# A change to a kernel

A Trainium2 kernel in Tile. Each change is traced through the code before it is run; then its result is given, and at the end why.

## The inputs

The reference program's inputs, by name, type and shape:

~~~text
x: float32 [32, 64, 256]
cond_1024: float32 [32, 256]
L0_cond_W_q: float32 [256, 256]
L0_cond_b_q: float32 [256]
L0_cond_W_kv: float32 [256, 512]
L0_cond_b_kv: float32 [512]
L0_cond_no_op_k: float32 [1, 16, 1, 16]
L0_cond_no_op_v: float32 [1, 16, 1, 16]
L0_cond_W_proj: float32 [256, 256]
L0_cond_b_proj: float32 [256]
L0_ffn_router_w: float32 [256, 8]
L0_ffn_router_b: float32 [8]
L0_ffn_w1: float32 [8, 256, 1024]
L0_ffn_b1: float32 [8, 1024]
L0_ffn_w2: float32 [8, 1024, 256]
L0_ffn_b2: float32 [8, 256]
L1_cond_gate_w: float32 [768, 4]
L1_cond_gate_b: float32 [4]
L1_cond_time_w: float32 [256, 8]
L1_cond_time_b: float32 [8]
L1_cond_ew1: float32 [4, 256, 1024]
L1_cond_eb1: float32 [4, 1024]
L1_cond_ew2: float32 [4, 1024, 256]
L1_cond_eb2: float32 [4, 256]
L1_cond_sw1: float32 [256, 1024]
L1_cond_sb1: float32 [1024]
L1_cond_sw2: float32 [1024, 256]
L1_cond_sb2: float32 [256]
L1_ffn_Wr: float32 [256, 8]
L1_ffn_br: float32 [8]
L1_ffn_W1: float32 [8, 256, 1024]
L1_ffn_b1: float32 [8, 1024]
L1_ffn_W2: float32 [8, 1024, 256]
L1_ffn_b2: float32 [8, 256]
L2_cond_Wx: float32 [256, 256]
L2_cond_Wh: float32 [256, 256]
L2_cond_b: float32 [256]
L2_ffn_Wr: float32 [256, 8]
L2_ffn_W1: float32 [8, 256, 1024]
L2_ffn_b1: float32 [8, 1024]
L2_ffn_W2: float32 [8, 1024, 256]
L2_ffn_b2: float32 [8, 256]
L3_cond_w_q: float32 [256, 256]
L3_cond_b_q: float32 [256]
L3_cond_w_k: float32 [256, 256]
L3_cond_b_k: float32 [256]
L3_cond_w_v: float32 [256, 256]
L3_cond_b_v: float32 [256]
L3_cond_w_o: float32 [256, 256]
L3_cond_b_o: float32 [256]
L3_cond_w_f1: float32 [256, 1024]
L3_cond_b_f1: float32 [1024]
L3_cond_w_f2: float32 [1024, 256]
L3_cond_b_f2: float32 [256]
L3_cond_w_ada: float32 [256, 1536]
L3_cond_b_ada: float32 [1536]
L3_ffn_w_gate: float32 [704, 256]
L3_ffn_w_up: float32 [704, 256]
L3_ffn_w_down: float32 [256, 704]
~~~

## The kernel

This version passes the check below. Parts that the changes do not touch are left out, as marked.

~~~python
import math
from contextlib import ExitStack
import concourse.bass as bass
import concourse.tile as tile
from concourse import mybir
from concourse.masks import make_identity
from concourse._compat import with_exitstack
F32 = mybir.dt.float32
BF16 = mybir.dt.bfloat16
I32 = mybir.dt.int32
U32 = mybir.dt.uint32
AF = mybir.ActivationFunctionType
# ... lines 13 to 16 left out
P = 128
NB = 32
NS = 64
N = NB * NS
NT = N // P
D = 256
DC = D // P
FF = 1024
FC = FF // P
NE = 8
NH = 16
HD = 16
GT = 4
NG = NT // GT
DX = D + NE
GR = 256
# ... lines 33 to 39 left out
class Kernel:
    def __init__(self, ctx, tc, I, out):
        self.ctx, self.tc, self.nc, self.I, self.out = ctx, tc, tc.nc, I, out
# ... lines 43 to 47 left out
        self.dp = pool("tables", 1, space=DRAM)
        self.psa = pool("psum_a", 4, space=PSUM)
        self.psw = pool("psum_w", 2, space=PSUM)
    def bank(self):
        return self.psa.tile([P, 512], F32, name="bank", tag="bank")
# ... lines 53 to 60 left out
    def row_broadcast(self, pool, name, row, width, parts=P, tag=None, engine=None):
        t = pool.tile([parts, width], F32, name=name, tag=tag or name)
        (engine or self.nc.sync).dma_start(t, row.partition_broadcast(parts))
        return t
    def transposed(self, out, srcs):
        ps = self.bank()
# ... lines 67 to 84 left out
    def constants(self):
        nc, cp, I = self.nc, self.cp, self.I
        self.ident = cp.tile([P, P], F32, name="ident")
# ... lines 88 to 92 left out
        self.before = cp.tile([P, P], F32, name="before")
        nc.gpsimd.memset(self.before, 1.0)
        nc.gpsimd.affine_select(self.before, self.before, pattern=[[1, P]], compare_op=ALU.is_gt,
                                fill=0.0, base=0, channel_multiplier=-1)
# ... lines 97 to 110 left out
        iota = cp.tile([P, P], I32, name="iota_i")
        nc.gpsimd.iota(iota, pattern=[[1, P]], base=0, channel_multiplier=0)
        self.iota = cp.tile([P, P], F32, name="iota")
        nc.vector.tensor_copy(self.iota, iota)
        part = cp.tile([P, 1], I32, name="part_i")
        nc.gpsimd.iota(part, pattern=[[0, 1]], base=0, channel_multiplier=1)
        self.part = cp.tile([P, 1], F32, name="part")
# ... lines 118 to 120 left out
        self.bias = {}
        rows = {"a": [("L0_ffn_b1", 64), ("L1_ffn_b1", 64)],
                "b": [("L1_cond_eb1", 32), ("L1_cond_sb1", 8), ("L2_ffn_b1", 64), ("L3_cond_b_f1", 8)]}
        for key, parts in rows.items():
            n = sum(k for _, k in parts)
            r = cp.tile([P, P], F32, name=f"bias_rows_{key}")
            cols = cp.tile([P, P], F32, name=f"bias_cols_{key}")
            at = 0
# ... lines 129 to 144 left out
        ps = self.bank()
# ... lines 146 to 150 left out
    def softmax(self, pool, out, logits, shape, scale=None):
# ... lines 152 to 157 left out
        ex = pool.tile([p, n, k], F32, name="sm_exp")
# ... lines 159 to 179 left out
    def count_before(self, pool, flags, ne=NE):
        nc = self.nc
        ps = self.bank()
# ... lines 183 to 194 left out
    def slots(self, pool, sel, capacity, name):
# ... lines 196 to 225 left out
        ps = self.bank()
# ... lines 227 to 240 left out
        read = self.cp.tile([P, NE * nchunk], I32, name=f"{name}_read")
# ... lines 242 to 245 left out
        add = self.cp.tile([P, NE * nchunk], I32, name=f"{name}_add")
        nc.vector.tensor_copy(add, tok)
        return read, add, nchunk
    def gates(self, pool, CT, w, b, name):
        nc = self.nc
        wr = pool.tile([P, DC, NE], F32, name=f"{name}_w")
        nc.sync.dma_start(wr, w.rearrange("(c p) e -> p c e", p=P))
        ps = self.bank()
        for t in range(NT):
            for c in range(DC):
                nc.tensor.matmul(ps[:, t * NE:(t + 1) * NE], CT[:, c, t * P:(t + 1) * P], wr[:, c, :],
                                 start=(c == 0), stop=(c == DC - 1))
        logits = pool.tile([P, NT, NE], F32, name=f"{name}_l")
        src = ps[:, :NT * NE].rearrange("p (t e) -> p t e", e=NE)
        if b is None:
            nc.vector.tensor_copy(logits, src)
        else:
            br = self.row_broadcast(pool, f"{name}_b", b, NE)
            nc.vector.tensor_tensor(logits, src, br.unsqueeze(1).to_broadcast([P, NT, NE]), ALU.add)
        return logits
    def load_w1(self, src, engine=None):
        w = self.wp.tile([P, DC, FF], F32, name="w1", tag="w1")
        (engine or self.nc.sync).dma_start(w, src.rearrange("(c p) f -> p c f", p=P))
        return w
    def load_w2(self, src, engine=None):
        w = self.wp.tile([P, FC, D], F32, name="w2", tag="w2")
        (engine or self.nc.sync).dma_start(w, src.rearrange("(f p) d -> p f d", p=P))
        return w
    def hidden(self, pool, xT, w1, bias, func, cols):
        nc = self.nc
        h = pool.tile([P, FC, cols], F32, name="hidden", tag="hidden")
        for f in range(FC):
            ps = self.bank()
            for c in range(DC):
                nc.tensor.matmul(ps[:, :cols], w1[:, c, f * P:(f + 1) * P], xT[:, c, :],
                                 start=(c == 0), stop=(c == DC - 1))
            nc.scalar.activation(h[:, f, :cols], ps[:, :cols], func, bias=bias[:, f:f + 1])
        return h
    def project(self, h, w2, at, rows):
        ps = self.bank()
        for f in range(FC):
            self.nc.tensor.matmul(ps[:rows, :D], h[:, f, at:at + rows], w2[:, f, :],
                                  start=(f == 0), stop=(f == FC - 1))
        return ps
    def routed(self, table, acc, read, add, nchunk, capacity, w1s, b1, w2s, b2s, name):
        nc, tc = self.nc, self.tc
        with tc.tile_pool(name=f"{name}_h", bufs=2) as hp, tc.tile_pool(name=f"{name}_g", bufs=2) as gp:
            for e in range(NE):
                w1, w2 = self.load_w1(w1s[e]), self.load_w2(w2s[e])
                b2 = self.row_broadcast(gp, "b2", b2s[e], D)
                xeT = gp.tile([P, DC, nchunk * P], F32, name="xeT")
                chunks = [(c, min(P, capacity - c * P)) for c in range(nchunk)]
                rows_of = []
                for c, rows in chunks:
                    xg = gp.tile([P, DX], F32, name="xg", tag=f"xg{c}")
                    nc.gpsimd.indirect_dma_start(
                        out=xg[:rows], out_offset=None, in_=table,
                        in_offset=bass.IndirectOffsetOnAxis(ap=read[:rows, e * nchunk + c:e * nchunk + c + 1], axis=0),
                        bounds_check=N - 1, oob_is_err=True)
                    rows_of.append(xg)
                    ps = self.bank()
                    for d in range(DC):
                        nc.tensor.transpose(ps[:, d * P:d * P + rows], xg[:rows, d * P:(d + 1) * P],
                                            self.ident[:rows, :rows])
                    self.evacuate(xeT[:, :, c * P:c * P + rows],
                                  ps[:, :D].rearrange("p (d q) -> p d q", q=P)[:, :, :rows])
                h = self.hidden(hp, xeT[:, :, :capacity], w1, b1[:, e * FC:(e + 1) * FC], AF.Gelu, capacity)
                for c, rows in chunks:
                    ps = self.project(h, w2, c * P, rows)
                    y = gp.tile([P, D], F32, name="y", bufs=4)
                    nc.vector.tensor_tensor(y[:rows], ps[:rows, :D], b2[:rows], ALU.add)
                    nc.scalar.activation(y[:rows], y[:rows], AF.Copy, scale=rows_of[c][:rows, D + e:D + e + 1])
                    nc.gpsimd.indirect_dma_start(
                        out=acc,
# ... lines 320 to 326 stand in the diff
        nc.vector.tensor_reduce(cnt, tot, AX.X, ALU.add)
        cnt_i = pool.tile([P, ne], I32, name="cv_cnt_i")
        nc.vector.tensor_scalar(cnt_i, cnt, float(GR - 1), None, ALU.add)
# ... lines 330 to 336 stand in the diff
        base = pool.tile([P, ne], F32, name="cv_base")
        nc.vector.tensor_tensor(base, ends, num, ALU.subtract)
        nc.vector.tensor_scalar(base, base, float(GR), None, ALU.mult)
        slot = pool.tile([P, ne, NT], F32, name="cv_slot")
        nc.vector.tensor_tensor(slot, pos, base.unsqueeze(2).to_broadcast([P, ne, NT]), ALU.add)
        slot_i = pool.tile([P, ne, NT], I32, name="cv_slot_i")
        nc.vector.tensor_copy(slot_i, slot)
# ... lines 344 to 357 stand in the diff
        oh_c = pool.tile(shape, BF16, name="pl_ohc")
        nc.vector.tensor_tensor(oh_c, chunk.unsqueeze(2).to_broadcast(shape),
                                which.unsqueeze(1).to_broadcast(shape), ALU.is_equal)
        give = pool.tile([P, ne, NT, 2, n], BF16, name="pl_give")
        ohv = oh_c.rearrange("p (e t) c -> p e t c", t=NT)
        nc.scalar.mul(give[:, :, :, 1], ohv, self.part)
        for e in range(ne):
            nc.gpsimd.tensor_tensor(
                give[:, e, :, 0], ohv[:, e], self.iota[:, 1:NT + 1].unsqueeze(2).to_broadcast([P, NT, n]), ALU.mult)
        ps = self.bank()
        for e in range(ne):
            oh = pool.tile([P, NT, P], BF16, name="pl_oh", bufs=2)
            nc.vector.tensor_tensor(
                oh, part[:, e, :].unsqueeze(2).to_broadcast([P, NT, P]),
                self.iota.unsqueeze(1).to_broadcast([P, NT, P]), ALU.is_equal)
            for t in range(NT):
                nc.tensor.matmul(ps[:, :2 * n], oh[:, t, :], give[:, e, t].rearrange("p k c -> p (k c)"),
                                 start=(e == 0 and t == 0), stop=(e == ne - 1 and t == NT - 1))
        got = pool.tile([P, 2, n], F32, name="pl_got")
        nc.vector.tensor_copy(got.rearrange("p k c -> p (k c)"), ps[:, :2 * n])
        tok = pool.tile([P, n], F32, name="pl_tok")
        nc.vector.tensor_scalar(tok, got[:, 0], -1.0, float(P), ALU.add, ALU.mult)
        nc.vector.tensor_tensor(tok, tok, got[:, 1], ALU.add)
        add = pool.tile([P, n], F32, name="pl_add")
        nc.vector.tensor_scalar(add, got[:, 0], 0.5, None, ALU.is_lt)
        lift = pool.tile([P, n], F32, name="pl_lift")
        nc.vector.tensor_scalar(lift, self.part.to_broadcast([P, n]), float(N + P), None, ALU.add)
# ... lines 385 to 396 stand in the diff
        nc.vector.tensor_tensor(past, ends.unsqueeze(1).to_broadcast([P, n, ne]),
                                which.unsqueeze(2).to_broadcast([P, n, ne]), ALU.is_le)
# ... lines 399 to 414 stand in the diff
        nc = self.nc
        ev = nc.values_load(expert, engines=[mybir.EngineType.SP], min_val=0, max_val=ne - 1,
                            skip_runtime_bounds_check_because="it is a sum of at most ne - 1 flags, cut at ne - 1")
        w1 = self.load_w1(w1s[bass.ds(ev, 1)].rearrange("e d f -> (e d) f"))
        w2 = self.load_w2(w2s[bass.ds(ev, 1)].rearrange("e f d -> (e f) d"))
        b2 = gp.tile([P, D], F32, name="b2")
        nc.sync.dma_start(b2, b2s[bass.ds(ev, 1)].rearrange("e d -> (e d)").partition_broadcast(P))
        xeT = gp.tile([P, DC, GR], F32, name="xeT")
        rows = []
        for c in range(GR // P):
            xg = gp.tile([P, DX], F32, name="xg", tag=f"xg{c}")
            nc.gpsimd.indirect_dma_start(
                out=xg, out_offset=None, in_=table,
                in_offset=bass.IndirectOffsetOnAxis(ap=read[:, c:c + 1], axis=0), bounds_check=N - 1, oob_is_err=True)
            gate = gp.tile([P, 2, NE], F32, name="gate", tag=f"gate{c}")
            nc.vector.tensor_tensor(gate[:, 0, :ne], xg[:, D:D + ne], one, ALU.mult)
            nc.vector.tensor_reduce(gate[:, 1, 0:1], gate[:, 0, :ne], AX.X, ALU.add)
            rows.append(gate[:, 1, 0:1])
            self.transposed(xeT[:, :, c * P:(c + 1) * P], [xg[:, d * P:(d + 1) * P] for d in range(DC)])
        h = self.hidden(hp, xeT, w1, b1, func, GR)
        for c in range(GR // P):
            ps = self.project(h, w2, c * P, P)
            y = gp.tile([P, D], F32, name="y", bufs=4)
            nc.vector.tensor_tensor(y, ps[:, :D], b2, ALU.add)
            nc.scalar.activation(y, y, AF.Copy, scale=rows[c])
# ... lines 440 to 464 stand in the diff
            most = ne * (N // GR)
            end = nc.values_load(left[0:1, 0:1], min_val=first, max_val=most,
# ... lines 467 to 474 stand in the diff
                    nc.vector.tensor_scalar(at[:, 1:], at[:, 1:], float(half), None, ALU.add)
    def layer0(self):
        nc, tc, I = self.nc, self.tc, self.I
        self.X = self.xp.tile([P, NT, D], F32, name="X", tag="X")
        x_rows = I["x"].rearrange("b s d -> (b s) d").rearrange("(t p) d -> p t d", p=P)
        for g in range(NG):
            nc.sync.dma_start(self.X[:, g * GT:(g + 1) * GT], x_rows[:, g * GT:(g + 1) * GT])
        XT = self.xp.tile([P, DC, N], F32, name="XT", tag="XT")
        self.to_features(XT, self.X)
        C = self.xp.tile([P, NT, DX], F32, name="C", tag="C")
        CT = self.xp.tile([P, DC, N], F32, name="CT", tag="CT")
        table = self.dp.tile([N, DX], F32, name="table0")
        self.acc = acc = self.dp.tile([N + P, D], F32, name="acc")
        self.acc_rows = acc_rows = acc.rearrange("(t p) d -> p t d", p=P)
        nc.scalar.dma_start(acc_rows[:, :NT], self.X)
        nc.scalar.dma_start(acc_rows[:, NT], self.X[:, 0])
        with tc.tile_pool(name="l0c", bufs=1) as kp, tc.tile_pool(name="l0t", bufs=2) as tp:
# ... lines 492 to 497 left out
            bq = self.row_broadcast(kp, "bq", I["L0_cond_b_q"], D)
            bkv = self.row_broadcast(kp, "bkv", I["L0_cond_b_kv"], 2 * D, parts=NB)
            bpr = self.row_broadcast(kp, "bpr", I["L0_cond_b_proj"], D)
            nk = self.row_broadcast(kp, "nk", I["L0_cond_no_op_k"].rearrange("a h b d -> (a h b d)"), D)
            nv = self.row_broadcast(kp, "nv", I["L0_cond_no_op_v"].rearrange("a h b d -> (a h b d)"), D)
            ps = self.bank()
# ... lines 504 to 507 left out
            for g in range(NG):
                kvt = tp.tile([P, GT, 2 * D], F32, name="kvt")
                s = tp.tile([P, GT, 2, NH], F32, name="s")
                for j in range(GT):
                    t = g * GT + j
                    ps = self.wide()
                    for c in range(DC):
                        nc.tensor.matmul(ps[:, :D], XT[:, c, t * P:(t + 1) * P], wq[:, c, :],
# ... lines 516 to 519 left out
                    nc.scalar.copy(kvt[:, j], ps[:, 512:])
# ... lines 521 to 523 left out
                    nc.vector.tensor_reduce(s[:, j].rearrange("p a h -> p (a h)"),
                                            prod.rearrange("p a (h d) -> p (a h) d", d=HD), AX.X, ALU.add)
# ... lines 526 to 533 left out
                at = tp.tile([P, GT, D], F32, name="at", bufs=1)
                at1 = tp.tile([P, GT, D], F32, name="at1", bufs=1)
                shape = [P, GT, NH, HD]
                for j in range(GT):
                    nc.gpsimd.tensor_tensor(
                        at[:, j].rearrange("p (h d) -> p h d", d=HD), nv.rearrange("p (h d) -> p h d", d=HD),
# ... lines 540 to 544 left out
                nc.vector.tensor_tensor(at, at, at1, ALU.add)
                for j in range(GT):
                    t = g * GT + j
                    atT = tp.tile([P, DC, P], F32, name="atT")
                    self.transposed(atT, [at[:, j, c * P:(c + 1) * P] for c in range(DC)])
                    ps = self.bank()
                    for c in range(DC):
                        nc.tensor.matmul(ps[:, :D], atT[:, c, :], wpr[:, c, :], start=(c == 0), stop=(c == DC - 1))
                    nc.vector.tensor_tensor(C[:, t, :D], ps[:, :D], bpr, ALU.add)
        self.to_features(CT, C)
        with tc.tile_pool(name="l0r", bufs=1) as rp:
            gates = self.gates(rp, CT, I["L0_ffn_router_w"], I["L0_ffn_router_b"], "r0")
            dev = self.softmax(rp, C[:, :, D:], gates, [P, NT, NE])
            nc.vector.tensor_scalar(dev, dev, -126.0 * math.log(2.0), None, ALU.max)
            rank = self.ranks(rp, dev, [P, NT, NE])
            nc.scalar.dma_start(table.rearrange("(t p) d -> p t d", p=P), C)
            sel = rp.tile([P, NE, NT], F32, name="sel")
            nc.vector.tensor_scalar(sel, rank.rearrange("p t e -> p e t"), 2.0, None, ALU.is_lt)
            capacity = max(1, math.ceil(N / NE * 1.25))
            read, add, nchunk = self.slots(rp, sel, capacity, "l0")
        self.routed(table, acc, read, add, nchunk, capacity, I["L0_ffn_w1"], self.bias["L0_ffn_b1"],
                    I["L0_ffn_w2"], I["L0_ffn_b2"], "l0f")
        self.X = self.xp.tile([P, NT, D], F32, name="X", tag="X")
        for g in range(NG):
            nc.sync.dma_start(self.X[:, g * GT:(g + 1) * GT], acc_rows[:, g * GT:(g + 1) * GT])
    def layer1(self):
        nc, tc, I = self.nc, self.tc, self.I
        E4 = 4
        seg = NS // 3
        XT = self.xp.tile([P, DC, N], F32, name="XT", tag="XT")
        self.to_features(XT, self.X)
# ... lines 576 to 582 stand in the diff
                a = kp.tile([P, DC * NB], F32, name=f"part{i}")
                nc.vector.tensor_reduce(a, xv[:, :, lo:hi], AX.X, ALU.add)
                parts.append(a)
            head, wrist, rest = parts
            agg = kp.tile([P, 3, DC * NB], F32, name="agg")
            nc.vector.tensor_tensor(agg[:, 1], head, rest, ALU.add)
            nc.vector.tensor_tensor(agg[:, 2], wrist, rest, ALU.add)
            nc.vector.tensor_tensor(agg[:, 0], agg[:, 1], wrist, ALU.add)
            for i, n in enumerate((NS, NS - seg, NS - seg)):
                nc.vector.tensor_scalar(agg[:, i], agg[:, i], 1.0 / n, None, ALU.mult)
            gw = kp.tile([P, 3 * DC, E4], F32, name="gw")
            nc.sync.dma_start(gw, I["L1_cond_gate_w"].rearrange("(c p) e -> p c e", p=P))
            tw = kp.tile([P, DC, 2 * E4], F32, name="tw")
            nc.sync.dma_start(tw, I["L1_cond_time_w"].rearrange("(c p) e -> p c e", p=P))
            gb = self.row_broadcast(kp, "gb", I["L1_cond_gate_b"], E4, parts=NB)
            tb = self.row_broadcast(kp, "tb", I["L1_cond_time_b"], 2 * E4, parts=NB)
            ps = self.bank()
            aggc = agg.rearrange("p i (c b) -> p (i c) b", b=NB)
            for i in range(3 * DC):
                nc.tensor.matmul(ps[:NB, :E4], aggc[:, i], gw[:, i], start=(i == 0), stop=(i == 3 * DC - 1))
            lg = kp.tile([NB, E4], F32, name="lg")
            nc.vector.tensor_tensor(lg, ps[:NB, :E4], gb, ALU.add)
            ps = self.bank()
            for c in range(DC):
                nc.tensor.matmul(ps[:NB, :2 * E4], self.siluT[:, c, :], tw[:, c, :], start=(c == 0), stop=(c == DC - 1))
            mod = kp.tile([NB, 2 * E4], F32, name="mod")
            nc.vector.tensor_tensor(mod, ps[:NB, :2 * E4], tb, ALU.add)
            nc.vector.scalar_tensor_tensor(lg, mod[:, :E4], 1.0, lg, ALU.add, ALU.mult)
            nc.vector.tensor_tensor(lg, lg, mod[:, E4:], ALU.add)
            score = kp.tile([NB, 1, E4], F32, name="score")
            self.softmax(kp, score, lg.unsqueeze(1), [NB, 1, E4])
            rank = self.ranks(kp, score, [NB, 1, E4])
            top = kp.tile([NB, E4], F32, name="top")
            nc.vector.scalar_tensor_tensor(top, rank[:, 0], 2.0, score[:, 0], ALU.is_lt, ALU.mult)
            tot = kp.tile([NB, 1], F32, name="tot")
            nc.vector.tensor_reduce(tot, top, AX.X, ALU.add)
# ... lines 619 to 621 left out
            ps = self.bank()
            for t in range(NT):
                nc.tensor.matmul(ps[:, t * E4:(t + 1) * E4], self.owner[:, t * P:(t + 1) * P], top, start=True, stop=True)
            mask = kp.tile([P, E4], F32, name="mask")
            nc.gpsimd.memset(mask, 1.0)
            half = kp.tile([P, 2, 2], F32, name="half")
            nc.gpsimd.memset(half, 1.0)
            for i, (lo, hi) in enumerate(((seg, 2 * seg), (0, seg))):
                nc.gpsimd.affine_select(half[:, i], half[:, i], pattern=[[-NS, 2]], compare_op=ALU.is_ge,
                                        fill=0.0, base=-lo, channel_multiplier=1)
                nc.gpsimd.affine_select(half[:, i], half[:, i], pattern=[[NS, 2]], compare_op=ALU.is_ge,
                                        fill=0.0, base=hi - 1, channel_multiplier=-1)
# ... lines 634 to 663 stand in the diff
            nc.sync.dma_start(self.X[:, g * GT:(g + 1) * GT], self.acc_rows[:, g * GT:(g + 1) * GT])
    def layer2(self):
        nc, tc, I = self.nc, self.tc, self.I
        table = self.dp.tile([N, DX], F32, name="table2")
        acc, acc_rows = self.acc, self.acc_rows
        XT = self.xp.tile([P, DC, N], F32, name="XT", tag="XT")
        self.to_features(XT, self.X)
        C = self.xp.tile([P, NT, DX], F32, name="C", tag="C")
        HT = self.xp.tile([P, DC, NB, NS], F32, name="HT", tag="CT")
        with tc.tile_pool(name="l2c", bufs=1) as kp:
            wx = kp.tile([P, DC, D], F32, name="wx")
# ... lines 675 to 680 left out
            for s0 in range(0, NS, steps):
                ps = self.wide()
                for m in range(DC):
                    out = ps[:, m * 512:(m + 1) * 512]
                    nc.tensor.matmul(out, b[:, m * P:(m + 1) * P], self.ones_row, start=True, stop=False)
                    for c in range(DC):
                        xs = XT[:, c, :].rearrange("p (b s) -> p s b", s=NS)[:, s0:s0 + steps, :]
                        nc.tensor.matmul(out, wx[:, c, m * P:(m + 1) * P], xs, start=False, stop=(c == DC - 1))
                for s in range(s0, s0 + steps):
                    at = (s - s0) * NB
                    for m in range(DC):
                        for c in range(DC):
                            before = self.condT[:, c, :] if s == 0 else HT[:, c, :, s - 1]
                            nc.tensor.matmul(ps[:, m * 512 + at:m * 512 + at + NB], wh[:, c, m * P:(m + 1) * P],
                                             before, start=False, stop=(c == DC - 1), skip_group_check=True)
                    nc.scalar.activation(HT[:, :, :, s],
                                         ps.rearrange("p (m x) -> p m x", m=DC)[:, :, at:at + NB], AF.Tanh)
        CT = HT.rearrange("p c b s -> p c (b s)")
        for t in range(NT):
            self.transposed(C[:, t, :D].rearrange("p (c q) -> p c q", q=P),
                            [CT[:, c, t * P:(t + 1) * P] for c in range(DC)])
        with tc.tile_pool(name="l2r", bufs=1) as rp:
            logits = self.gates(rp, CT, I["L2_ffn_Wr"], None, "r2")
            self.softmax(rp, C[:, :, D:], logits, [P, NT, NE])
            nc.scalar.dma_start(table.rearrange("(t p) d -> p t d", p=P), C)
            k = max(4, math.ceil(N * 2.0 / NE))
            sel = self.top_tokens(rp, C[:, :, D:], k)
            read, add, nchunk = self.slots(rp, sel, k, "l2")
        self.routed(table, acc, read, add, nchunk, k, I["L2_ffn_W1"], self.bias["L2_ffn_b1"],
                    I["L2_ffn_W2"], I["L2_ffn_b2"], "l2f")
        self.X = self.xp.tile([P, NT, D], F32, name="X", tag="X")
        for g in range(NG):
            nc.sync.dma_start(self.X[:, g * GT:(g + 1) * GT], acc_rows[:, g * GT:(g + 1) * GT])
    def top_tokens(self, pool, scores, k):
# ... lines 715 to 719 left out
        kth = pool.tile([P, NE], I32, name="tk_kth")
        nc.vector.memset(kth, 0)
        trial = pool.tile([P, NE], I32, name="tk_try")
        step = pool.tile([P, NE], I32, name="tk_step")
        flag = pool.tile(full, F32, name="tk_flag")
        cnt = pool.tile([P, NE], F32, name="tk_cnt")
        for bit in range(29, -1, -1):
            nc.vector.tensor_scalar(trial, kth, 1 << bit, None, ALU.bitwise_or)
            nc.vector.tensor_tensor(flag, sc, wide(trial.bitcast(F32)), ALU.is_ge)
            nc.vector.tensor_reduce(cnt, flag, AX.X, ALU.add)
            ps = self.bank()
            nc.tensor.matmul(ps[:, :NE], self.ones, cnt, start=True, stop=True)
            nc.vector.tensor_scalar(step, ps[:, :NE], k - 0.5, float(1 << bit), ALU.is_ge, ALU.mult)
            nc.vector.tensor_tensor(kth, kth, step, ALU.bitwise_or)
        above = pool.tile(full, F32, name="tk_gt")
        nc.vector.tensor_tensor(above, sc, wide(kth.bitcast(F32)), ALU.is_gt)
        nc.vector.tensor_reduce(cnt, above, AX.X, ALU.add)
        ps = self.bank()
        nc.tensor.matmul(ps[:, :NE], self.ones, cnt, start=True, stop=True)
        left = pool.tile([P, NE], F32, name="tk_left")
        nc.vector.tensor_scalar(left, ps[:, :NE], -1.0, float(k), ALU.mult, ALU.add)
        nc.vector.tensor_tensor(flag, sc, wide(kth.bitcast(F32)), ALU.is_equal)
        earlier, _ = self.count_before(pool, flag)
        nc.vector.tensor_tensor(earlier, earlier, wide(left), ALU.is_lt)
        nc.vector.tensor_tensor(flag, flag, earlier, ALU.mult)
        nc.vector.tensor_tensor(above, above, flag, ALU.add)
        return above
    def weighted_biases(self, pool, acc, coef, b, k, add=False):
        nc = self.nc
        for t in range(NT):
            ps = self.bank()
            nc.tensor.transpose(ps[:k, :P], coef[:, t, :], self.ident)
            cT = pool.tile([NE, P], F32, name="coefT", bufs=2)
            nc.scalar.copy(cT[:k], ps[:k, :P])
            ps = self.bank()
            nc.tensor.matmul(ps[:, :D], cT[:k], b, start=True, stop=True)
            if add:
                nc.vector.tensor_tensor(acc[:, t], acc[:, t], ps[:, :D], ALU.add)
            else:
                nc.vector.tensor_copy(acc[:, t], ps[:, :D])
    def dense(self, hp, xT, w1, b1, func, w2, acc, coef):
        for g in range(NG):
            h = self.hidden(hp, xT[:, :, g * 512:(g + 1) * 512], w1, b1, func, 512)
            for j in range(GT):
                t = g * GT + j
                ps = self.project(h, w2, j * P, P)
                self.nc.vector.scalar_tensor_tensor(acc[:, t], ps[:, :D], coef[:, t], acc[:, t], ALU.mult, ALU.add)
    def entmax(self, pool, logits):
        nc = self.nc
        full, one = [P, NT, NE], [P, NT]
        wide = lambda a: a.unsqueeze(2).to_broadcast(full)
        xs = pool.tile(full, F32, name="em_x")
        nc.vector.tensor_scalar(xs, logits, 0.5, None, ALU.mult)
        mx = pool.tile(one, F32, name="em_max")
        nc.vector.tensor_reduce(mx, xs, AX.X, ALU.max)
        lo = pool.tile(one, F32, name="em_lo")
        nc.vector.tensor_scalar(lo, mx, -1.0, None, ALU.add)
        dm = pool.tile(one, F32, name="em_dm")
        nc.vector.tensor_scalar(dm, mx, -((1.0 / NE) ** 0.5), None, ALU.add)
        nc.vector.tensor_tensor(dm, dm, lo, ALU.subtract)
        mid = pool.tile(one, F32, name="em_mid")
        f_lo = pool.tile(one, F32, name="em_flo")
        f_mid = pool.tile(one, F32, name="em_fmid")
        dev = pool.tile(full, F32, name="em_dev")
        p = pool.tile(full, F32, name="em_p")
        def powers(tau, f):
            nc.vector.tensor_tensor(dev, xs, wide(tau), ALU.subtract)
            nc.vector.scalar_tensor_tensor(p, dev, 0.0, dev, ALU.max, ALU.mult)
            nc.vector.tensor_reduce(f, p, AX.X, ALU.add)
        powers(lo, f_lo)
        nc.vector.tensor_scalar(f_lo, f_lo, -1.0, None, ALU.add)
        for _ in range(25):
            nc.vector.tensor_scalar(dm, dm, 0.5, None, ALU.mult)
            nc.vector.tensor_tensor(mid, lo, dm, ALU.add)
            powers(mid, f_mid)
            nc.vector.scalar_tensor_tensor(f_mid, f_mid, -1.0, f_lo, ALU.add, ALU.mult)
            nc.vector.scalar_tensor_tensor(f_mid, f_mid, 0.0, dm, ALU.is_ge, ALU.mult)
            nc.vector.tensor_tensor(lo, lo, f_mid, ALU.add)
        powers(mid, f_mid)
        nc.vector.reciprocal(f_mid, f_mid)
        nc.vector.tensor_tensor(p, p, wide(f_mid), ALU.mult)
        gate = pool.tile(full, F32, name="em_gate")
        nc.vector.scalar_tensor_tensor(gate, p, 1e-9, p, ALU.is_gt, ALU.mult)
        return gate
    def adaln(self):
        nc, tc, I = self.nc, self.tc, self.I
        self.ada = self.cp.tile([NB, 6 * D], F32, name="ada")
        with tc.tile_pool(name="ada", bufs=1) as kp:
            w = kp.tile([P, DC, 6 * D], F32, name="w_ada")
            nc.sync.dma_start(w, I["L3_cond_w_ada"].rearrange("(c p) f -> p c f", p=P))
            b = self.row_broadcast(kp, "b_ada", I["L3_cond_b_ada"], 6 * D, parts=NB)
            for i in range(3):
                ps = self.bank()
                cols = slice(i * 512, (i + 1) * 512)
                for c in range(DC):
                    nc.tensor.matmul(ps[:NB, :], self.condT[:, c, :], w[:, c, cols], start=(c == 0), stop=(c == DC - 1))
                nc.vector.tensor_tensor(self.ada[:, cols], ps[:NB, :], b[:, cols], ALU.add)
            for i in (1, 4):
                cols = self.ada[:, i * D:(i + 1) * D]
                nc.vector.tensor_scalar(cols, cols, 1.0, None, ALU.add)
    def ada_rows(self, t, i, n):
        ps = self.bank()
# ... lines 822 to 831 left out
        nc.vector.tensor_reduce(sc, blocks(src), AX.X, ALU.max, apply_absolute_value=True)
# ... lines 833 to 852 left out
    def fp4_weights(self):
        nc, tc, I = self.nc, self.tc, self.I
# ... lines 855 to 860 left out
        with tc.tile_pool(name="fp4w", bufs=1) as kp, tc.tile_pool(name="fp4t", bufs=1) as tp:
# ... lines 862 to 875 left out
            for r in range(DC):
# ... lines 877 to 880 left out
                for k in range(KC):
                    rows = min(P, KF - k * P)
# ... lines 883 to 997 left out
    def layer3_attention(self, Y):
        nc, tc, I = self.nc, self.tc, self.I
        HC = NH // DC
        with tc.tile_pool(name="l3k", bufs=1) as kp, tc.tile_pool(name="l3t", bufs=2) as tp:
# ... lines 1002 to 1009 left out
            of = kp.tile([P, HC], F32, name="of")
# ... lines 1011 to 1026 left out
            for g in range(NG):
# ... lines 1028 to 1054 left out
                for j in range(GT):
# ... lines 1056 to 1075 left out
                    ex = tp.tile(shape, F32, name="ex")
# ... lines 1077 to 1128 left out
    def layer3_ffn(self, Y, w1, w2):
        nc, tc, I = self.nc, self.tc, self.I
        with tc.tile_pool(name="l3f", bufs=1) as kp, tc.tile_pool(name="l3ft", bufs=2) as tp:
            b2 = self.row_broadcast(kp, "b2", I["L3_cond_b_f2"], D)
            b1 = self.bias["L3_cond_b_f1"]
# ... lines 1134 to 1162 left out
    def layer3_glu(self, Y):
        nc, tc = self.nc, self.tc
        KF, KC = self.KF, self.KC
        half = KF // 2
        out = self.out.rearrange("b s d -> (b s) d")
        with tc.tile_pool(name="l3g", bufs=2) as tp:
            for t in range(NT):
# ... lines 1170 to 1174 left out
                for i in range(2):
                    cols = slice(i * half, (i + 1) * half)
# ... lines 1177 to 1185 left out
                for k0 in range(0, KC, 3):
                    ps = self.bank()
                    for k in range(k0, k0 + 3):
                        rows = min(P, KF - k * P)
                        nc.tensor.transpose(ps[:rows, (k - k0) * P:(k - k0 + 1) * P], hq[:, k * P:k * P + rows], self.ident)
                    for k in range(k0, k0 + 3):
                        rows = min(P, KF - k * P)
                        self.evacuate(hT[:rows, k], ps[:rows, (k - k0) * P:(k - k0 + 1) * P])
                ps = self.wide()
                for k in range(KC):
                    rows = min(P, KF - k * P)
# ... lines 1197 to 1200 left out
    def layer3(self):
        I = self.I
        w1, w2 = self.load_w1(I["L3_cond_w_f1"]), self.load_w2(I["L3_cond_w_f2"])
# ... lines 1204 to 1238 left out
~~~

## The check

Each version is built for the chip and then run in the instruction-level simulator with its race detector on. The run must end, and the outputs must be finite and agree with the reference within bounds. A version can fail by a data race, a semaphore race, a deadlock, NaN or inf, wrong values, a read of memory that it has not written, or a refusal by the build. The simulator fills memory that was never written with NaN and refuses most reads of bytes that still belong to an earlier tile. Tile gives a tile its slot at its first write; tiles of one tag take their slots in the order in which the code first writes them, while other ready work may be reordered; a deadlock over slots is found when the kernel is built.

## Change 1, to the kernel above

~~~diff
--- before.py
+++ after.py
@@ -320,7 +320,7 @@
                         out_offset=bass.IndirectOffsetOnAxis(ap=add[:rows, e * nchunk + c:e * nchunk + c + 1], axis=0),
                         in_=y[:rows], in_offset=None, bounds_check=N + P - 1, oob_is_err=True,
                         compute_op=ALU.add)
-    def cover(self, pool, sel, ne):
+    def cover(self, rp, pool, sel, ne):
         nc = self.nc
         pos, tot = self.count_before(pool, sel, ne)
         cnt = pool.tile([P, ne], F32, name="cv_cnt")
@@ -330,7 +330,7 @@
         nc.vector.tensor_scalar(cnt_i, cnt_i, GR.bit_length() - 1, None, ALU.logical_shift_right)
         num = pool.tile([P, ne], F32, name="cv_num")
         nc.vector.tensor_copy(num, cnt_i)
-        ends = self.rp.tile([P, ne], F32, name="cv_ends")
+        ends = rp.tile([P, ne], F32, name="cv_ends")
         nc.vector.tensor_copy(ends[:, 0:1], num[:, 0:1])
         for e in range(1, ne):
             nc.vector.tensor_tensor(ends[:, e:e + 1], ends[:, e - 1:e], num[:, e:e + 1], ALU.add)
@@ -344,14 +344,14 @@
         part_i = pool.tile([P, ne, NT], I32, name="cv_part_i")
         nc.vector.tensor_scalar(part_i, slot_i, P - 1, None, ALU.bitwise_and)
         nc.vector.tensor_scalar(slot_i, slot_i, 7, None, ALU.logical_shift_right)
-        part = self.rp.tile([P, ne, NT], F32, name="cv_part")
+        part = rp.tile([P, ne, NT], F32, name="cv_part")
         nc.vector.tensor_copy(part, part_i)
-        chunk = self.rp.tile([P, ne * NT], F32, name="cv_chunk")
+        chunk = rp.tile([P, ne * NT], F32, name="cv_chunk")
         nc.vector.tensor_copy(chunk, slot_i.rearrange("p e t -> p (e t)"))
         nc.vector.scalar_tensor_tensor(part, part, 1.0, sel, ALU.add, ALU.mult)
         nc.vector.tensor_scalar(part, part, -1.0, None, ALU.add)
         return part, chunk, ends
-    def places(self, pool, part, chunk, ne, which):
+    def places(self, rp, pool, part, chunk, ne, which):
         nc = self.nc
         n = which.shape[-1]
         shape = [P, ne * NT, n]
@@ -385,12 +385,12 @@
         nc.vector.tensor_tensor(add, add, lift, ALU.mult)
         nc.vector.tensor_tensor(add, add, tok, ALU.add)
         nc.vector.tensor_scalar(tok, tok, 0.0, None, ALU.max)
-        read_i = self.rp.tile([P, n], I32, name="pl_read_i")
+        read_i = rp.tile([P, n], I32, name="pl_read_i")
         nc.vector.tensor_copy(read_i, tok)
-        add_i = self.rp.tile([P, n], I32, name="pl_add_i")
+        add_i = rp.tile([P, n], I32, name="pl_add_i")
         nc.vector.tensor_copy(add_i, add)
         return read_i, add_i
-    def group_experts(self, pool, ends, b1, ne, which):
+    def group_experts(self, rp, pool, ends, b1, ne, which):
         nc = self.nc
         n = which.shape[-1]
         past = pool.tile([P, n, ne], F32, name="ge_past")
@@ -399,16 +399,16 @@
         ex = pool.tile([P, n], F32, name="ge_ex")
         nc.vector.tensor_reduce(ex, past, AX.X, ALU.add)
         nc.vector.tensor_scalar(ex, ex, float(ne - 1), None, ALU.min)
-        ex_i = self.rp.tile([P, n], I32, name="ge_ex_i")
+        ex_i = rp.tile([P, n], I32, name="ge_ex_i")
         nc.vector.tensor_copy(ex_i, ex)
-        one = self.rp.tile([P, n, ne], F32, name="ge_one")
+        one = rp.tile([P, n, ne], F32, name="ge_one")
         nc.vector.tensor_tensor(one, ex.unsqueeze(2).to_broadcast([P, n, ne]),
                                 self.iota[:, :ne].unsqueeze(1).to_broadcast([P, n, ne]), ALU.is_equal)
         full = [P, n, FC, ne]
         mul = pool.tile(full, F32, name="ge_mul")
         nc.vector.tensor_tensor(mul, one.unsqueeze(2).to_broadcast(full),
                                 b1.rearrange("p (e f) -> p f e", f=FC).unsqueeze(1).to_broadcast(full), ALU.mult)
-        cols = self.rp.tile([P, n, FC], F32, name="ge_cols")
+        cols = rp.tile([P, n, FC], F32, name="ge_cols")
         nc.vector.tensor_reduce(cols, mul, AX.X, ALU.add)
         return ex_i, one, cols
     def group(self, hp, gp, table, acc, read, add, expert, one, b1, func, w1s, w2s, b2s, ne):
@@ -440,25 +440,26 @@
             nc.gpsimd.indirect_dma_start(
                 out=acc, out_offset=bass.IndirectOffsetOnAxis(ap=add[:, c:c + 1], axis=0),
                 in_=y, in_offset=None, bounds_check=N + P - 1, oob_is_err=True, compute_op=ALU.add)
-    def chosen(self, sel, ne, table, acc, func, w1s, b1, w2s, b2s, first, name):
+    def prepare(self, rp, pool, sel, ne, b1, first):
+        nc = self.nc
+        half = GR // P
+        part, chunk, ends = self.cover(rp, pool, sel, ne)
+        ex, one, cols = self.group_experts(rp, pool, ends, b1, ne, self.iota[:, :first])
+        read, add = self.places(rp, pool, part, chunk, ne, self.iota[:, :first * half])
+        left = rp.tile([P, 1], I32, name="left")
+        rest = pool.tile([P, 1], F32, name="rest")
+        nc.vector.tensor_scalar(rest, ends[:, ne - 1:ne], float(first), None, ALU.max)
+        nc.vector.tensor_copy(left, rest)
+        at = rp.tile([P, half + 1], F32, name="at")
+        nc.vector.memset(at[:, 0:1], float(first))
+        for c in range(half):
+            nc.vector.memset(at[:, c + 1:c + 2], float(first * half + c))
+        return part, chunk, ends, ex, one, cols, read, add, left, at
+    def chosen(self, rp, plan, ne, table, acc, func, w1s, b1, w2s, b2s, first, name):
         nc, tc = self.nc, self.tc
         half = GR // P
-        with ExitStack() as stack:
-            self.rp = stack.enter_context(tc.tile_pool(name=f"{name}_r", bufs=1))
-            with tc.tile_pool(name=f"{name}_p", bufs=1) as pool:
-                part, chunk, ends = self.cover(pool, sel, ne)
-                ex, one, cols = self.group_experts(pool, ends, b1, ne, self.iota[:, :first])
-                read, add = self.places(pool, part, chunk, ne, self.iota[:, :first * half])
-                left = self.rp.tile([P, 1], I32, name="left")
-                rest = pool.tile([P, 1], F32, name="rest")
-                nc.vector.tensor_scalar(rest, ends[:, ne - 1:ne], float(first), None, ALU.max)
-                nc.vector.tensor_copy(left, rest)
-                at = self.rp.tile([P, half + 1], F32, name="at")
-                nc.vector.memset(at[:, 0:1], float(first))
-                for c in range(half):
-                    nc.vector.memset(at[:, c + 1:c + 2], float(first * half + c))
-            hp = stack.enter_context(tc.tile_pool(name=f"{name}_h", bufs=2))
-            gp = stack.enter_context(tc.tile_pool(name=f"{name}_g", bufs=2))
+        part, chunk, ends, ex, one, cols, read, add, left, at = plan
+        with tc.tile_pool(name=f"{name}_h", bufs=2) as hp, tc.tile_pool(name=f"{name}_g", bufs=2) as gp:
             for g in range(first):
                 self.group(hp, gp, table, acc, read[:, g * half:(g + 1) * half], add[:, g * half:(g + 1) * half],
                            ex[0:1, g:g + 1], one[:, g], cols[:, g], func, w1s, w2s, b2s, ne)
@@ -467,8 +468,8 @@
                                  skip_runtime_bounds_check_because="a count of groups, at least first")
             with tc.For_i(first, end, 1):
                 with tc.tile_pool(name=f"{name}_q", bufs=1) as pool:
-                    ex, one, cols = self.group_experts(pool, ends, b1, ne, at[:, 0:1])
-                    read, add = self.places(pool, part, chunk, ne, at[:, 1:])
+                    ex, one, cols = self.group_experts(pool, pool, ends, b1, ne, at[:, 0:1])
+                    read, add = self.places(pool, pool, part, chunk, ne, at[:, 1:])
                     self.group(hp, gp, table, acc, read, add, ex[0:1, 0:1], one[:, 0], cols[:, 0],
                                func, w1s, w2s, b2s, ne)
                     nc.vector.tensor_scalar(at[:, 0:1], at[:, 0:1], 1.0, None, ALU.add)
@@ -576,7 +577,20 @@
         CX = self.xp.tile([P, NT, DX], F32, name="C", tag="C")
         C = CX[:, :, :D]
         CT = self.xp.tile([P, DC, N], F32, name="CT", tag="CT")
-        with tc.tile_pool(name="l1h", bufs=2) as hp, tc.tile_pool(name="l1", bufs=1) as kp:
+        table = self.dp.tile([N, DX], F32, name="table_x")
+        nc.scalar.dma_start(table[:, :D].rearrange("(t p) d -> p t d", p=P), self.X)
+        accc = self.dp.tile([N + P, D], F32, name="acc_c")
+        first = 15
+        with ExitStack() as outer:
+            rp = outer.enter_context(tc.tile_pool(name="l1s", bufs=1))
+            zero = rp.tile([P, D], F32, name="zero")
+            nc.gpsimd.memset(zero, 0.0)
+            nc.scalar.dma_start(accc.rearrange("(t p) d -> p t d", p=P),
+                                zero.unsqueeze(1).to_broadcast([P, NT + 1, D]))
+            sb2 = self.row_broadcast(rp, "sb2", I["L1_cond_sb2"], D)
+            stack = ExitStack()
+            hp = stack.enter_context(tc.tile_pool(name="l1h", bufs=2))
+            kp = stack.enter_context(tc.tile_pool(name="l1", bufs=1))
             parts = []
             xv = XT.rearrange("p c (b s) -> p (c b) s", s=NS)
             for i, (lo, hi) in enumerate(((0, seg), (seg, 2 * seg), (2 * seg, NS))):
@@ -634,30 +648,47 @@
             off = kp.tile([P, 2], F32, name="off")
             nc.vector.tensor_reduce(off, half, AX.X, ALU.add)
             nc.vector.tensor_tensor(mask[:, 1:3], mask[:, 1:3], off, ALU.subtract)
-            coef = kp.tile([P, NT, E4 + 1], F32, name="coef")
-            nc.vector.memset(coef[:, :, E4:], 1.0)
-            nc.vector.tensor_tensor(coef[:, :, :E4], ps[:, :NT * E4].rearrange("p (t e) -> p t e", e=E4),
+            coef = rp.tile([P, NT, E4], F32, name="coef")
+            nc.vector.tensor_tensor(coef, ps[:, :NT * E4].rearrange("p (t e) -> p t e", e=E4),
                                     mask.unsqueeze(1).to_broadcast([P, NT, E4]), ALU.mult)
-            b2 = kp.tile([E4 + 1, D], F32, name="b2")
-            nc.sync.dma_start(b2[:E4], I["L1_cond_eb2"])
-            nc.sync.dma_start(b2[E4:E4 + 1], I["L1_cond_sb2"].unsqueeze(0))
-            self.weighted_biases(kp, C, coef, b2, E4 + 1)
-            for e in range(E4 + 1):
-                shared = e == E4
-                w1 = self.load_w1(I["L1_cond_sw1"] if shared else I["L1_cond_ew1"][e])
-                w2 = self.load_w2(I["L1_cond_sw2"] if shared else I["L1_cond_ew2"][e])
-                b1 = self.bias["L1_cond_sb1"] if shared else self.bias["L1_cond_eb1"][:, e * FC:(e + 1) * FC]
-                self.dense(hp, XT, w1, b1, AF.Gelu_apprx_tanh, w2, C, coef[:, :, e:e + 1])
+            nc.scalar.dma_start(table[:, D:D + E4].rearrange("(t p) e -> p t e", p=P), coef)
+            sel = kp.tile([P, E4, NT], F32, name="sel")
+            nc.vector.tensor_scalar(sel, coef.rearrange("p t e -> p e t"), 0.0, None, ALU.is_gt)
+            plan = self.prepare(rp, kp, sel, E4, self.bias["L1_cond_eb1"], first)
+            def shared(g, w1, w2):
+                h = self.hidden(hp, XT[:, :, g * GR:(g + 1) * GR], w1, self.bias["L1_cond_sb1"],
+                                AF.Gelu_apprx_tanh, GR)
+                for j in range(GR // P):
+                    ps = self.project(h, w2, j * P, P)
+                    nc.vector.tensor_tensor(C[:, g * GR // P + j], ps[:, :D], sb2, ALU.add)
+            w1, w2 = self.load_w1(I["L1_cond_sw1"]), self.load_w2(I["L1_cond_sw2"])
+            for g in range(N // GR // 2):
+                shared(g, w1, w2)
+            stack.close()
+            hp = outer.enter_context(tc.tile_pool(name="l1i", bufs=2))
+            self.chosen(rp, plan, E4, table, accc, AF.Gelu_apprx_tanh, I["L1_cond_ew1"],
+                        self.bias["L1_cond_eb1"], I["L1_cond_ew2"], I["L1_cond_eb2"], first, "l1c")
+            w1, w2 = self.load_w1(I["L1_cond_sw1"]), self.load_w2(I["L1_cond_sw2"])
+            rows = accc.rearrange("(t p) d -> p t d", p=P)
+            for i, g in enumerate((*range(N // GR // 2, N // GR), *range(N // GR // 2))):
+                if i < N // GR // 2:
+                    shared(g, w1, w2)
+                part = hp.tile([P, GR // P, D], F32, name="part")
+                tiles = slice(g * GR // P, (g + 1) * GR // P)
+                nc.sync.dma_start(part, rows[:, tiles])
+                nc.vector.tensor_tensor(C[:, tiles], C[:, tiles], part, ALU.add)
         self.to_features(CT, C)
-        with tc.tile_pool(name="l1g", bufs=1) as kp:
-            logits = self.gates(kp, CT, I["L1_ffn_Wr"], I["L1_ffn_br"], "r1")
-            gate = self.entmax(kp, logits)
-            nc.vector.tensor_copy(CX[:, :, D:], gate)
-            table = self.dp.tile([N, DX], F32, name="table1")
-            nc.scalar.dma_start(table.rearrange("(t p) d -> p t d", p=P), CX)
-            sel = kp.tile([P, NE, NT], F32, name="sel")
-            nc.vector.tensor_scalar(sel, gate.rearrange("p t e -> p e t"), 0.0, None, ALU.is_gt)
-            self.chosen(sel, NE, table, self.acc, AF.Relu, I["L1_ffn_W1"], self.bias["L1_ffn_b1"],
+        table = self.dp.tile([N, DX], F32, name="table1")
+        with tc.tile_pool(name="l1r", bufs=1) as rp:
+            with tc.tile_pool(name="l1g", bufs=1) as kp:
+                logits = self.gates(kp, CT, I["L1_ffn_Wr"], I["L1_ffn_br"], "r1")
+                gate = self.entmax(kp, logits)
+                nc.vector.tensor_copy(CX[:, :, D:], gate)
+                nc.scalar.dma_start(table.rearrange("(t p) d -> p t d", p=P), CX)
+                sel = kp.tile([P, NE, NT], F32, name="sel")
+                nc.vector.tensor_scalar(sel, gate.rearrange("p t e -> p e t"), 0.0, None, ALU.is_gt)
+                plan = self.prepare(rp, kp, sel, NE, self.bias["L1_ffn_b1"], 14)
+            self.chosen(rp, plan, NE, table, self.acc, AF.Relu, I["L1_ffn_W1"], self.bias["L1_ffn_b1"],
                         I["L1_ffn_W2"], I["L1_ffn_b2"], 14, "l1f")
         self.X = self.xp.tile([P, NT, D], F32, name="X", tag="X")
         for g in range(NG):
~~~

### Trace

1. The hunks, in order.
 - `cover`, `places` and `group_experts` take `rp` as an argument in place of `self.rp`. Their tags `cv_ends`, `cv_part`, `cv_chunk`, `pl_read_i`, `pl_add_i`, `ge_ex_i`, `ge_one` and `ge_cols` follow it.
 - `prepare` is split out of `chosen`. It makes `left`, `at` and the plan.
 - Outside its loop `chosen` opens only `_h` and `_g`. The `For_i` body passes `pool, pool`.
 - Layer 1 adds the DRAM tiles `table_x` [2048, 264] and `acc_c` [2176, 256], and the pools `l1s`, `l1h`, `l1` and `l1i`. The tiles `zero` and `sb2` are new.
 - The dense experts become routed groups with `ne=4, first=15`. The shared expert runs in 256-column groups, half before and half after `chosen`.
 - The `l1f` part is rearranged around a pool `l1r`.

2. Names. `prepare` returns ten values: `part, chunk, ends, ex, one, cols, read, add, left, at`. `chosen` unpacks the same ten in that order. No printed line of the changed functions uses `self.rp` any longer. `shared` closes over `hp`, which is rebound to `l1i` after `stack.close()`. Its later calls therefore use the open pool.

3. Pool order. `l1s` opens first, then `l1h`, then `l1`. `stack.close()` closes `l1` and `l1h`, leaving `l1s`. Then `l1i` opens, and `chosen` opens and closes its own pools. The nesting is last in, first out. What must outlive `l1` is the plan, `coef` and `sb2`, and all of these come from `rp`. `sel`, `rest` and `pl_give` come from `kp` and are not read after the close.

4. Shapes with `ne = 4`. `bias["L1_cond_eb1"]` has 32 columns and splits as `(e f)` with f = 8, giving e = 4. `ge_mul` is [P, 15, 8, 4]. `places` gets n = 30, so the matmul writes 60 columns of one bank. `pl_give` is [P, 4, 16, 2, 30] in BF16, 7680 bytes. The inside of `count_before` is left out; it already takes `ne`.

5. Group indices. At g = 0 the reads are columns 0:2, at g = 7 columns 14:16, at g = 14 columns 28:30 of 30. `at` starts as [15, 30, 31], the next group and its two chunks. Each loop trip adds 1 and, by `float(half)`, 2. `left` is at least 15 by `ALU.max`. Four experts of at most 8 groups give 32, which is `most`.

6. Can a group beyond the real count spoil a row? For an empty slot `got` is 0, so `tok` = -128 and `add` = N + P + part - 128 = N + part. The read index is cut to 0. The sum lands in rows 2048 to 2175 of `acc_c`, distinct for each partition and never read back. The expert is cut to 3 by `ALU.min`. A live slot gives its token once per expert, so no index repeats within one DMA. The Trainium skill's DMA page requires that for accumulate-add.

7. Is `acc_c` written before it is added to? `zero` is memset, then broadcast to [P, 17, 256] over all 2176 rows. The repeat is on the source side, which the same page allows. The scatters and the final reads `rows[:, tiles]` name the same DRAM tile, so Tile places waits between the accumulates and before the reads. That meets the page's rule of waiting on the earlier DMA's semaphore.

8. Is `table_x` written before the gather? `table[:, :D]` comes from `self.X`, columns 0 to 255. `table[:, D:D + E4]` comes from `coef`, columns 256 to 259. Columns 260 to 263 are written by no line. The gather has `out=xg, in_=table` with `xg` of `DX` = 264 columns, so each row carries four unwritten floats into `xg[:, 260:264]`. In the simulator these are NaN.

9. Who reads those four? The gate reads `xg[:, D:D + ne]`, which is 256 to 259. The transposes read `xg[:, d * P:(d + 1) * P]`, which is 0 to 255. `gate[:, 0, :ne]` is reduced over 4 columns. No arithmetic meets the NaN. The bytes belong to no earlier tile, since `table_x` is a tile of its own in `dp`. The move itself remains: a DMA copies words that were never written. Whether a pure copy counts as a failing read is not settled by any printed line, so this stays an open risk.

10. Values. Before, C was the coefficient-weighted biases plus dense outputs. Now each routed row is (project + b2) times its `coef`, selected by `one`. Tokens with `coef` = 0 are left out and contributed 0 before. `mask` is 0 or 1 and `top` is not negative, so `is_gt` 0 selects every contribution. The shared expert had coefficient 1.0; now it is `ps + sb2`. The sum is the same up to rounding.

11. Coverage of C. `shared(g)` writes tiles 2g and 2g + 1. Groups 0 to 3 run before `chosen`. The last loop runs g = 4, 5, 6, 7, each with `shared` first, then 0 to 3 with only the addition. At i = 0 tiles 8:10 are written, then added to; at i = 7 tiles 6:8 are added to. Every tile gets one write and one addition, and `to_features(CT, C)` follows.

12. Slots. The first shared `w1`, `w2` are last read by `shared(3)`, before the loads in `chosen`. They are loaded anew afterwards, so no old weight is held across. `l1i` tags `hidden` and `part` have two slots; each tile's last reader comes in its own trip. In the `For_i` body, `pl_read_i` and `ge_cols` now live in the body's own pool, are written once per trip and are read by `group` before it closes. `part`, `chunk`, `ends` and `at` stay in `rp`. No cycle appears.

13. Operands. `coef` is formed by the Vector engine from one PSUM input and SBUF `mask`. `shared` adds PSUM to SBUF `sb2`. The GpSimd operations touch only SBUF and DRAM. A hidden group uses 256 of 512 bank columns.

14. Space. The old `hidden` in `l1h` took 16 KiB twice; now it takes 8 KiB twice, against about 24 KiB of plan tiles in `kp`. During `chosen`, `l1i` adds about 20 KiB beside `_h` and `_g`. The sizes of `cp` and `wp` are left out, so no total can be formed.

15. Layer 1's second part. `plan` is made with `rp` = `l1r` while `l1g` is open. `gate` and `sel` are read there only, and `table1` is filled from the whole of `CX`, whose last eight columns `gate` writes. This matches the old flow.

16. Weighing. Indices, lifetimes, values and operand rules close. The riskiest new access is the 264-column gather from a table with four unwritten columns. The line that keeps it out of the results is `xg[:, D:D + ne]` with `ne` = 4. Should the copy itself be refused, the failure would be an unwritten read at the first group. The forecast is a pass, with that doubt kept.

Verdict before the run: it passes the check (chance of passing: 57 in 100).

### Result

The version produced NaN or inf.

~~~text
NonfiniteError: table_x_2269 has 512 nan elements, 1.5151515151515151% of the runs that the gather moves
~~~

## Trying a fix

Steps 8 and 9 found it. `table_x` is fed on 260 of 264 columns, and 4 of 264 is 1.515%; 512 is four columns of the 128 rows of one gather. The repair writes columns 260 to 263; `zero` already holds finite words for them.

~~~diff
--- before.py
+++ after.py
@@ -588,4 +588,6 @@
             nc.scalar.dma_start(accc.rearrange("(t p) d -> p t d", p=P),
                                 zero.unsqueeze(1).to_broadcast([P, NT + 1, D]))
+            nc.scalar.dma_start(table[:, D + E4:].rearrange("(t p) e -> p t e", p=P),
+                                zero[:, :NT * (NE - E4)].rearrange("p (t e) -> p t e", e=NE - E4))
             sb2 = self.row_broadcast(rp, "sb2", I["L1_cond_sb2"], D)
             stack = ExitStack()
~~~

Three DMAs now cover columns 0:256, 256:260 and 260:264 for all 2048 rows, so no gather moves unwritten words. The source is 64 columns of `zero`, viewed as 16 tiles by 4, which matches the destination. No tile or on-chip space is added, and Tile orders the new write before the gathers. What remains is a fault that the NaN hid, in the runtime loop or in the values. Chance of passing: 84 in 100.

The patched version passed the check.

The run confirms that the stored `zero` columns remove the NaN and that the rest of the change passes; the patched version was not run on a chip. The patch cures the unwritten read: the gathered words now have a writer, and no result changes, since none used them. It costs one more small store, which gathers from `table_x` must wait for. A `coef` of `NE` columns, zero beyond `E4` and stored whole into `table[:, D:]`, would also fill the rows; `sel` and the product with `mask` would then have to name only the first `E4` columns (not run).

## Why change 1 failed

The rule that decides is the check's own: memory never written is NaN, and the message shows that the gather's source is tested even though a gather only copies.

Before the change the layer's conditional experts were dense and gathered nothing, and the printed tables that were gathered were filled whole, `table1` from all of `CX`.

By the code only the checker objects: the gate reads `xg[:, D:D + ne]` and the transposes read columns below `D`, so leftover bytes on a chip would reach no result (not run).

The trace in hindsight. Step 9 went wrong. It rightly showed that no later reader uses the four columns found in step 8, but then held that "Whether a pure copy counts as a failing read is not settled by any printed line", and step 16 turned that into a pass.

The check as stated fails a version for NaN or for a read of memory it has not written, and makes no exception for a copy. The gather moves whole rows on every schedule, so this was a certain event, not an open doubt.

Step 16 also expected an unwritten-read refusal if any; the message reports NaN instead. Step 14's "plan tiles in `kp`" are workspace such as `pl_give` and `pl_oh`; the plan's lasting tiles are in `rp`. Two slips change nothing: step 1 lists `l1h` and `l1` as added, though the old layer had both, and step 3 lists `coef` among what must outlive `l1`, though no line reads it after the close.

To carry over. When a table is now filled by column slices instead of one whole-tile store, add up the written columns against the width every gather moves; in this check a gather that copies unwritten columns fails even if nothing reads them afterwards.
